# A change to a kernel

A Trainium2 kernel in raw Bass. Each change is traced through the code before it is run; then its result is given, and at the end why.

## The inputs

The reference program's inputs, by name, type and shape:

~~~text
x: float32 [8, 128, 512]
itok_B_1_7: int32 [8]
itok_Bx16_0_63: int32 [8, 16]
itok_B_207_1644: int32 [8]
L0_cond_weight: float32 [512, 512]
L0_cond_bias: float32 [512]
L0_cond_lora_a_weights: float32 [8, 16, 512]
L0_cond_lora_b_weights: float32 [8, 512, 16]
L0_cond_scaling_factors: float32 [8]
L0_attn_w_qkv: float32 [768, 512]
L0_attn_b_qkv: float32 [768]
L0_attn_w_dense: float32 [512, 512]
L0_attn_b_dense: float32 [512]
L0_cond2_Wq: float32 [4096, 512]
L0_cond2_Wk: float32 [1024, 512]
L0_cond2_Wv: float32 [1024, 512]
L0_cond2_Wo: float32 [512, 4096]
L0_cond2_q_norm_w: float32 [128]
L0_cond2_k_norm_w: float32 [128]
L0_cond2_k_cache: float32 [64, 32, 8, 128]
L0_cond2_v_cache: float32 [64, 32, 8, 128]
L0_ffn_W: float32 [512, 512]
L0_ffn_b: float32 [512]
L0_ffn_A: float32 [64, 512]
L0_ffn_B: float32 [512, 64]
L0_ffn_gate_w: float32 [4, 512]
L0_ffn_gate_b: float32 [4]
~~~

## The kernel

This version passes the check below. Parts that the changes do not touch are left out, as marked.

~~~python
from contextlib import ExitStack
import numpy as np
import concourse.bass as bass
from concourse import mybir
ALU = mybir.AluOpType
ACT = mybir.ActivationFunctionType
AX = mybir.AxisListType
F32 = mybir.dt.float32
F32R = mybir.dt.float32r
BF16 = mybir.dt.bfloat16
I32 = mybir.dt.int32
P = 128
B, S, D = 8, 128, 512
KT = D // P
H1, G1, D1 = 32, 8, 16
R1 = 16
C1 = 8
QKV1 = (H1 + 2 * G1) * D1
G, REP, HD = 8, 4, 128
PAGES, PSIZE, NPP = 64, 32, 16
L = PSIZE * NPP
LT = L // P
NT = LT + 1
QKV2 = (REP + 2) * HD
SCALE2 = 1.0 / float(np.sqrt(HD))
EPS = 1e-6
EARLY = 12
# ... lines 28 to 33 stand in the diff
MAXR, NR = 64, 4
W3 = D + NR + MAXR
def wait(eng, sem, value):
    if isinstance(value, int) and value <= 0:
        return
    eng.wait_ge(sem, value)
def hold(eng):
    eng.nop(nofuse=True)
def wide(ap, n):
    return ap.unsqueeze(2).broadcast_to([ap.shape[0], ap.shape[1], n])
def over(ap, n):
    return ap.unsqueeze(1).broadcast_to([ap.shape[0], n, ap.shape[1]])
def gather(sp, t, pages, kv_dram, gathered, n):
    page = sp.value_load(pages[0:1, n:n + 1], min_val=0, max_val=PAGES - 1)
    sp.dma_start(kv_dram[n // NPP, :, n % NPP], t["kv"][bass.ds(page, 1)].rearrange("a g n -> (a g) n")).then_inc(gathered, 16)
def phase1(nc, ctx, t, x1t_h, x1t_l, ident, consts, raw, raw_in, x1_dram, kv_dram, pages, gathered, ps):
    with ExitStack() as memory:
        sb = lambda n, s, d=F32: memory.enter_context(nc.sbuf_tensor("a_" + n, s, d))
        sem = lambda n: ctx.enter_context(nc.semaphore("a_" + n))
# ... lines 53 to 63 left out
        low = sb("low", [P, P])
# ... lines 65 to 107 left out
        pt_ps, pv_done = sem("pt_ps"), sem("pv_done")
        pt_sb = [sem("pt_sb_dve"), sem("pt_sb_act")]
        ri_sb, pn_sb, cxt_sb, zero_sb = sem("ri_sb"), sem("pn_sb"), sem("cxt_sb"), sem("zero_sb")
        de_ps, xb_sb, x1_sb, x1_out = sem("de_ps"), sem("xb_sb"), sem("x1_sb"), sem("x1_out")
# ... lines 112 to 123 left out
        def run_sync(sp, ahead):
# ... lines 125 to 130 left out
            def store(b):
                sp.wait_ge(x1_sb, b + 1)
                sp.dma_start(x1_dram[bass.ds(b, 1)].rearrange("b s d -> (b s) d"), x1[:, b % 2]).then_inc(x1_out, 16)
# ... lines 134 to 173 left out
        def run_tensor(pe, ahead):
# ... lines 175 to 182 left out
            def cond(a):
# ... lines 184 to 187 left out
                for o in range(KT):
# ... lines 189 to 193 left out
                    mm = pe.matmul(ps[:, M1, o * P:(o + 1) * P], lb[:, o * P:(o + 1) * P], low[:], start=False, stop=True)
# ... lines 195 to 222 left out
            def scores(b, half):
                if half == 0:
                    pe.wait_ge(qt_sb, b + 1)
                    pe.wait_ge(bd_sb, b + 1)
                wait(pe, masked, 8 * b + 4 * half)
                for k in (2 * half, 2 * half + 1):
                    cols = slice(k % 2 * 2 * P, (k % 2 + 1) * 2 * P)
                    for r in range(4):
                        rows = slice(ROWS * r, ROWS * (r + 1))
                        mm = pe.matmul(ps[:, SC[r], cols], qt[rows, k], bd[rows, k].rearrange("p j s -> p (j s)"),
                                       start=True, stop=True)
                        if k % 2 == 1:
                            mm.then_inc(sc_ps, 1)
            def turn_probs(b, c):
                pe.wait_ge(pn_sb, 8 * b + c + 1)
                wait(pe, pt_sb[(c + 1) % 2], 4 * b + (c + 1) // 2)
                for j in range(4):
                    mm = pe.transpose(ps[:, PT, j * P:(j + 1) * P], pr[:, c % 4, j], ident[:])
                mm.then_inc(pt_ps, 1)
# ... lines 242 to 274 left out
            def slot(b):
                if inside(b - 1):
                    turn_probs(b - 1, 6)
# ... lines 278 to 282 left out
                if inside(b - 1):
                    turn_probs(b - 1, 7)
                if inside(b):
                    scores(b, 1)
# ... lines 287 to 291 left out
                if inside(b):
                    turn_probs(b, 0)
# ... lines 294 to 298 left out
                if inside(b):
                    turn_probs(b, 1)
# ... lines 301 to 304 left out
                if inside(b):
                    turn_probs(b, 2)
                if inside(b - 1):
                    dense(b - 1)
                if inside(b):
                    turn_probs(b, 3)
# ... lines 311 to 317 left out
                if inside(b):
                    turn_probs(b, 4)
                if inside(b + 1):
                    scores(b + 1, 0)
                if b == LAST:
                    turn_next_k(Item(0, 0))
                if inside(b):
                    turn_probs(b, 5)
# ... lines 326 to 330 left out
        def run_scalar(act, ahead):
            def low_out(a):
# ... lines 333 to 336 left out
                act.activation(low[:], ps[:, M0, 0:P], ACT.Copy, scale=chosen[:, a:a + 1]).then_inc(low_sb, 1)
            def y_out(a):
# ... lines 339 to 343 left out
                for o in range(KT):
                    op = act.activation(yt[:, o], ps[:, M1, o * P:(o + 1) * P], ACT.Identity, bias=b_cond[:, o:o + 1])
                op.then_inc(yt_sb, 1)
            def qt_out(a):
                act.wait_ge(qt_ps, a + 1)
                wait(act, sc_ps, 8 * a)
                act.activation(qt[:].rearrange("p k s -> p (k s)"), ps[:, M1, :], ACT.Copy).then_inc(qt_sb, 1)
            def exponent(b, c):
                act.wait_ge(bias_sb, 8 * b + c + 1)
                wait(act, pt_ps, 8 * b + c - 3)
                for j in range(4):
                    h = 4 * c + j
                    op = act.activation(pr[:, c % 4, j], sm[:, c % 2, j], ACT.Exp, bias=nb[:, h:h + 1],
                                        scale=1.0 / D1, accum_out=rs[:, h:h + 1])
                op.then_inc(exp_done, 1)
            def probs_out(b, c):
                act.wait_ge(pt_ps, 8 * b + c + 1)
                wait(act, pv_done, b - 1)
                act.activation(pt[:, b % 2, c].rearrange("p j s -> p (j s)"), ps[:, PT, :], ACT.Copy).then_inc(pt_sb[1], 1)
            def context_out(d):
                act.wait_ge(pv_done, d + 1)
                wait(act, de_ps, d)
                act.activation(cxt[:].rearrange("p k s -> p (k s)"), ps[:, context_bank(d), :], ACT.Copy).then_inc(cxt_sb, 1)
            def x1_high(d):
                act.wait_ge(xt_ps, d + 1)
                act.activation(x1t_h[:, bass.ds(d, 1)].rearrange("p b k s -> p (b k s)"), ps[:, M0, :], ACT.Copy).then_inc(xh_sb, 1)
            next_q_weights, next_kv_weights, next_squares, next_kv, next_queries, next_cache_keys, next_keys, next_cache_values = ahead
            def slot(b):
                if inside(b + 1):
                    low_out(b + 1)
                if inside(b):
                    exponent(b, 0)
                    exponent(b, 1)
# ... lines 377 to 382 left out
                if inside(b):
                    exponent(b, 2)
                    exponent(b, 3)
                if b == LAST - 1:
                    next_q_weights(0, 0)
                if inside(b):
                    exponent(b, 4)
# ... lines 390 to 397 left out
                if inside(b):
                    exponent(b, 5)
# ... lines 400 to 403 left out
                if inside(b):
                    exponent(b, 6)
# ... lines 406 to 420 left out
                if inside(b):
                    exponent(b, 7)
# ... lines 423 to 433 left out
            act.activation(scrap[:], vz[:, 0, 0], ACT.Copy)
# ... lines 435 to 437 left out
        def run_vector(dve, ahead):
# ... lines 439 to 491 left out
            def probs_out(b, c):
                dve.wait_ge(pt_ps, 8 * b + c + 1)
# ... lines 494 to 499 left out
            def residual(d):
# ... lines 501 to 503 left out
                wait(dve, x1_out, 16 * (d - 1))
                dve.tensor_tensor(x1[:, d % 2], ps[:, M0, :], xb[:, d % 2], ALU.add).then_inc(x1_sb, 1)
            def x1_rest(d):
                dve.wait_ge(xh_sb, d + 1)
                dve.tensor_tensor(x1t_l[:, bass.ds(d, 1)].rearrange("p b k s -> p (b k s)"), ps[:, M0, :],
                                  x1t_h[:, bass.ds(d, 1)].rearrange("p b k s -> p (b k s)"), ALU.subtract).then_inc(xl_sb, 1)
# ... lines 510 to 649 left out
    return (run_sync, run_tensor, run_scalar, run_vector, run_gpsimd), (xl_sb, x1_out)
def tables(nc, ctx, memory, t, consts):
    mask_row, cw, sw = consts
    sb = lambda n, s, d=F32: memory.enter_context(nc.sbuf_tensor("t_" + n, s, d))
    sem = lambda n: ctx.enter_context(nc.semaphore("t_" + n))
# ... lines 655 to 679 left out
    def table_angles(dve):
# ... lines 681 to 685 left out
        then(dve, dve.tensor_scalar(turns[:], turns[:], 12582912.0, None, ALU.subtract))
# ... lines 687 to 712 left out
    sb = lambda n, s, d: ctx.enter_context(nc.sbuf_tensor(n, s, d))
    return (sb("mask_row", [P, B, NT * P], BF16),
            sb("cw", [P, B, 2, HD], F32), sb("sw", [P, B, 2, HD], F32))
class Item:
# ... lines 717 to 721 left out
    def before(self):
        if isinstance(self.n, int) and self.n == 0:
            return None
        return Item(self.g, self.b - 1) if self.b else Item(self.g - 1, B - 1)
    def exists(self):
        return not (isinstance(self.g, int) and self.g >= G)
def phase3(nc, ctx, t, ident, w_h, w_l, x1t_l, cw, sw, raw, hacc, x1_dram, out, ps, x1_out,
           k_ps, qab_sb, kab_sb, wql_sb, wkvl_sb, qtl_sb, knl_sb, mx_sb, pl_sb, h_sb):
    sb = lambda n, s, d=F32: ctx.enter_context(nc.sbuf_tensor("c_" + n, s, d))
    sem = lambda n: ctx.enter_context(nc.semaphore("c_" + n))
    NX = NR + MAXR
    DONE = G * B
    CUT = W3 // 2
    F, GL = (0, 2, 4), (7, 1, 5, 3, 1, 5, 3, 1)
# ... lines 736 to 738 left out
    lowt_of = lambda b: ps[:, LT if b else 3, 0:P]
    rows_of = lambda b: ps[:, F[b % 3], :]
    HT, LT = 6, 7
# ... lines 742 to 755 left out
    low = sb("low", [P, 2, 2, MAXR])
# ... lines 757 to 769 left out
    def load(sp):
# ... lines 771 to 774 left out
        sp.wait_ge(qab_sb, DONE)
        sp.wait_ge(kab_sb, DONE)
        sp.wait_ge(x1_out, 16 * B)
# ... lines 778 to 784 left out
    def turn(pe, b):
        wait(pe, htl_sb, b)
        if b == 0:
            pe.wait_ge(qtl_sb, DONE)
        pe.wait_ge(h_sb, REP * (DONE - B + b + 1))
# ... lines 790 to 799 left out
    def gate(pe, b):
        pe.wait_ge(htl_sb, b + 1)
        if b == 0:
            pe.wait_ge(wql_sb, KT * (G + 1))
            pe.wait_ge(wkvl_sb, G + 1)
            pe.wait_ge(knl_sb, DONE)
        if b == 1:
            pe.wait_ge(mx_sb, REP * DONE)
        if b == 2:
            pe.wait_ge(h_sb, REP * DONE)
        wait(pe, y_sb, b - 2)
        product(pe, b, second_of(b), slice(CUT, W3), True).then_inc(gl_ps, 1)
    def rest(pe, b):
# ... lines 813 to 824 stand in the diff
            pe.wait_ge(btl_sb, 1)
        pe.wait_ge(lowtl_sb, b + 1)
        for cols in (slice(0, CUT), slice(CUT, D)):
            pe.matmul(rows_of(b)[:, cols], lowt[:, b % 2], bt_h[:, cols], start=False, stop=False)
            mm = pe.matmul(rows_of(b)[:, cols], lowt[:, b % 2], bt_l[:, cols], start=False, stop=cols.stop == D)
        mm.then_inc(done_ps, 1)
    def batches(pe):
        rest(pe, 1)
        add_low_rank(pe, 0)
        turn(pe, 3)
        for b in range(2, B):
            gate(pe, b)
            low_rank(pe, b - 1)
# ... lines 838 to 843 left out
    def h_out(act, b):
        act.wait_ge(ht_ps, b + 1)
        wait(act, f_ps, b - 1)
        act.activation(flat(ht_h[b % 2]), ps[:, HT, :], ACT.Copy).then_inc(hth_sb, 1)
    def low_out(act, b):
        act.wait_ge(lowt_ps, b + 1)
        wait(act, done_ps, b - 1)
        act.activation(lowt[:, b % 2], lowt_of(b), ACT.Copy).then_inc(lowth_sb, 1)
    def split_b(act):
        act.wait_ge(weights_in, 32)
        act.activation(bt_h, bt, ACT.Copy).then_inc(bth_sb, 1)
# ... lines 855 to 859 left out
    def h_rest(dve, b):
        dve.wait_ge(hth_sb, b + 1)
        dve.tensor_tensor(flat(ht_l[b % 2]), ps[:, HT, :], flat(ht_h[b % 2]), ALU.subtract).then_inc(htl_sb, 1)
    def choose(dve, b):
# ... lines 864 to 877 left out
        for j in range(2):
            op = dve.scalar_tensor_tensor(out=low[:, k, j], in0=most[:, j], scalar=expert[:, k:k + 1], in1=gate_of(b)[:, NR:NX],
# ... lines 880 to 884 left out
    def low_rest(dve, b):
        dve.wait_ge(lowth_sb, b + 1)
        half = slice(MAXR, 2 * MAXR)
        dve.tensor_tensor(lowt[half, b % 2], lowt_of(b)[half], lowt[half, b % 2], ALU.subtract).then_inc(lowtl_sb, 1)
    def finish(dve, b):
        dve.wait_ge(done_ps, b + 1)
        dve.tensor_tensor(hacc[:, b], rows_of(b), hacc[:, b], ALU.add).then_inc(y_sb, 1)
    def rows_dve(dve):
        add_second(dve, 0)
        for b in range(1, B):
# ... lines 895 to 898 left out
            if b + 2 < B:
                h_rest(dve, b + 2)
        low_rest(dve, B - 1)
        finish(dve, B - 1)
    def prepare(pool):
        pool.wait_ge(bth_sb, 1)
        pool.tensor_tensor(bt_l, bt, bt_h, ALU.subtract).then_inc(btl_sb, 1)
# ... lines 906 to 909 left out
    return ((load_small, load, store), (turn, gate, rest, low_rank, batches), (h_out, split_b, rows_act),
            (h_rest, choose, rows_dve), prepare)
def phase2(nc, t, x1t_h, x1t_l, ident, consts, raw, raw_in, half, kv_dram, x1_dram, out, pages, gathered, ps, first_stage):
    mask_row, cw, sw = consts
    with ExitStack() as ctx:
        sb = lambda n, s, d=F32: ctx.enter_context(nc.sbuf_tensor("b_" + n, s, d))
        sem = lambda n: ctx.enter_context(nc.semaphore("b_" + n))
        (sync_first, tensor_first, scalar_first, vector_first, gpsimd_first), (xl_sb, x1_out) = first_stage
        SC, PT, OT, SM, PJQ, PJK = 0, 2, 4, 5, 6, 7
        OUT = (SM, OT, OT, SM)
        NK = NT * P
        CUT = NK // 2
# ... lines 922 to 924 left out
        cv = sb("cv", [P, LT, HD])
        squares_out = sb("squares_out", [P, REP + 1, HD])
        ra, rb = sb("ra", [P, REP, HD]), sb("rb", [P, REP, HD])
        ka, kb = sb("ka", [P, HD]), sb("kb", [P, HD])
        qt_h, qt_l = sb("qt_h", [P, 2, REP * P], F32R), sb("qt_l", [P, 2, REP * P], F32R)
        kt_h, kt_l = sb("kt_h", [P, 2, NK], F32R), sb("kt_l", [P, 2, NK], F32R)
        vn_h, vn_l = sb("vn_h", [P, 4, HD], F32R), sb("vn_l", [P, 4, HD], F32R)
        ss = sb("ss", [P, REP + 1])
        rstd = sb("rstd", [P, 4, REP + 1])
        v_h, v_l = sb("v_h", [P, 2, LT, HD], F32R), sb("v_l", [P, 2, LT, HD], F32R)
        sm = sb("sm", [P, 2, NK])
        pf = sb("pf", [P, 2, NK])
        mx, nb = sb("mx", [P, 2, REP]), sb("nb", [P, 2, REP])
        rs, ri = sb("rs", [P, 2, REP]), sb("ri", [P, 2, REP])
        p_h, p_l = sb("p_h", [P, NT, REP * P], F32R), sb("p_l", [P, NT, REP * P], F32R)
# ... lines 940 to 945 stand in the diff
        woh_sb, wol_sb = sem("woh_sb"), sem("wol_sb")
        k_ps, q_ps, qt_ps, kn_ps = sem("k_ps"), sem("q_ps"), sem("qt_ps"), sem("kn_ps")
        sc_ps, pt_ps, pv_ps, wo_ps = sem("sc_ps"), sem("pt_ps"), sem("pv_ps"), sem("wo_ps")
        qsq_sb, ksq_sb, vnh_sb, vnl_sb = sem("qsq_sb"), sem("ksq_sb"), sem("vnh_sb"), sem("vnl_sb")
        ms_sb, rstd_sb = sem("ms_sb"), sem("rstd_sb")
        qab_sb, qr_sb, kab_sb, kab2_sb, kr_sb = sem("qab_sb"), sem("qr_sb"), sem("kab_sb"), sem("kab2_sb"), sem("kr_sb")
        qth_sb, qtl_sb, kch_sb, kcl_sb = sem("qth_sb"), sem("qtl_sb"), sem("kch_sb"), sem("kcl_sb")
# ... lines 953 to 958 stand in the diff
        turned_row = flat_ps[:, PT * 512:PT * 512 + NK].rearrange("p (i s) -> p i s", s=P)
        def slots(eng, slot):
            def head(g):
                for b in range(B):
                    m = Item(g, b)
                    one, two = m.ahead(1), m.ahead(2)
                    slot(m, one if one.exists() else None, two if two.exists() else None, m.before())
            for g in range(G):
                head(g)
        def swapped(ap, h):
            return ap.rearrange("p (h t d) -> p h t d", h=h, t=2)[:, :, ::-1, :]
        def halves(ap, h):
            return ap.rearrange("p h (t d) -> p h t d", t=2)
        def kv_width(g):
            return W3 - D if isinstance(g, int) and g == G else QKV2 - D
        end = Item(G - 1, B - 1)
# ... lines 975 to 980 stand in the diff
            def chunk(g, c):
                if c < KT:
                    wait(sp, wol_sb, KT * (g - 1) + c + 1)
                else:
                    wait(sp, wql_sb, KT * (g + 1))
                    wait(sp, wkvl_sb, g + 1)
                if isinstance(g, int) and g == G:
                    src = t["w3"][c:c + 1]
                else:
                    src = t["w2"][bass.ds(g, 1), c] if c < KT else t["wo2"][bass.ds(g, 1), c - KT]
                sp.dma_start(raw[:, c % KT, 0:src.shape[-1]], src.rearrange("g p n -> (g p) n")).then_inc(raw_in[c % KT], 16)
            def rows(m):
                wait(sp, kcl_sb, m.n)
                keys = kv_dram[m.b, m.g, :, 0:HD * PSIZE].rearrange("j (d s) -> d j s", d=HD)
                sp.dma_start(ck[:].rearrange("p (j s) -> p j s", s=PSIZE), keys).then_inc(ck_in, 16)
                wait(sp, vcl_sb, m.n)
# ... lines 997 to 1003 stand in the diff
                    rows(two)
                if two and two.g == 0 and two.b in (2, 3, 4, 5):
                    first = EARLY * B + 2 * TAIL + ITEM * (two.b - 2)
                    for n in range(first, first + ITEM):
                        gather(sp, t, pages, kv_dram, gathered, n)
                if m and m.b == 3:
                    for c in range(KT):
                        chunk(m.g + 1, c)
                if m and m.b == 7 and one:
                    for c in range(KT, 2 * KT):
                        chunk(m.g + 1, c)
            def first_out_weights():
                for c in range(KT, 2 * KT):
# ... lines 1017 to 1024 left out
        def _(pe):
# ... lines 1026 to 1050 left out
                mm.then_inc(qt_ps, 1)
            def turn_new(m):
                pe.wait_ge(kr_sb, m.n + 1)
                pe.transpose(ps[:, PJK, 0:P], ka[:], ident[:]).then_inc(kn_ps, 1)
            def scores(m, h):
                k = m.b % 2
                if h == 0:
                    pe.wait_ge(qtl_sb, m.n + 1)
                    pe.wait_ge(kcl_sb, m.n + 1)
                    pe.wait_ge(knl_sb, m.n + 1)
                wait(pe, mx_sb, REP * m.n + h)
                q = slice(h * P, (h + 1) * P)
                for bank, place, keys in ((SC, slice(LEAD, 512), slice(0, CUT)), (SC + 1, slice(0, CUT), slice(CUT, NK))):
                    mm = three(ps[:, bank, place], (qt_h[:, k, q], qt_l[:, k, q]), (kt_h[:, k, keys], kt_l[:, k, keys]))
# ... lines 1065 to 1071 stand in the diff
            def value_pairs(m):
                k = m.b % 2
                return [(v_h[:, k, i], v_l[:, k, i], i) for i in range(LT)] + [(vn_h[:, m.b % 4], vn_l[:, m.b % 4], LT)]
# ... lines 1075 to 1086 stand in the diff
            def out(m, h):
                if h == 0:
                    if m.n == 0:
                        pe.wait_ge(xl_sb, B)
                    pe.wait_ge(ol_sb, m.n + 1)
                    pe.wait_ge(wol_sb, KT * (m.g + 1))
                    wait(pe, h_sb, REP * m.n)
                if h == 2:
                    pe.wait_ge(h_sb, REP * m.n + 2)
                tile = slice(h * P, (h + 1) * P)
# ... lines 1097 to 1146 stand in the diff
            low_rows(pe, 0)
            for h in range(REP):
                out(end, h)
            batches(pe)
        @block.scalar
        def _(act):
            def q_weights(g, c):
                if c == 0:
                    wait(act, q_ps, B * g)
                act.wait_ge(raw_in[c], 16 * (2 * g + 1))
                act.activation(w_h[:, c, 0:D], raw[:, c, 0:D], ACT.Copy).then_inc(wqh_sb, 1)
            def kv_weights(g):
                wait(act, k_ps, B * g)
                cols = slice(D, D + kv_width(g))
                act.activation(w_h[:, :, cols], raw[:, :, cols], ACT.Copy).then_inc(wkvh_sb, 1)
            def out_weights(g, c):
                act.wait_ge(raw_in[c], 16 * (2 * g + 2))
                wait(act, wo_ps, REP * B * g)
                act.activation(wo_h[:, c], raw[:, c, 0:D], ACT.Copy).then_inc(woh_sb, 1)
# ... lines 1166 to 1171 left out
            def new_kv(m):
# ... lines 1173 to 1175 left out
                wait(act, pv_ps, m.n - 3)
                act.activation(vn_h[:, m.b % 4], ps[:, PJK, HD:2 * HD], ACT.Copy).then_inc(vnh_sb, 1)
            def queries(m):
                act.wait_ge(qt_ps, m.n + 1)
                wait(act, sc_ps, REP * (m.n - 1))
                act.activation(qt_h[:, m.b % 2], ps[:, PJQ, :], ACT.Copy).then_inc(qth_sb, 1)
            def cache_keys(m):
                act.wait_ge(ck_in, 16 * (m.n + 1))
                wait(act, sc_ps, REP * (m.n - 1))
                act.activation(kt_h[:, m.b % 2, 0:L], ck[:], ACT.Copy).then_inc(kch_sb, 1)
            def new_keys(m):
                act.wait_ge(kn_ps, m.n + 1)
                act.activation(kt_h[:, m.b % 2, L:], ps[:, PJK, 0:P], ACT.Copy).then_inc(knh_sb, 1)
            def cache_values(m):
# ... lines 1190 to 1212 stand in the diff
                    high(last, 3)
                if m.n == end.n:
# ... lines 1215 to 1252 stand in the diff
            slots(act, slot)
            high(end, 3)
            h_out(act, 2)
            split_b(act)
            output(end)
            rows_act(act)
        @block.vector
        def _(dve):
            def rope_products(m):
                dve.wait_ge(qsq_sb, m.n + 1)
                wait(dve, qt_ps, m.n)
                q = ps[:, PJQ, :]
                dve.tensor_tensor(ra[:], q.rearrange("p (h d) -> p h d", h=REP), over(cw[:, m.b, 0], REP), ALU.mult)
                sines = sw[:, m.b, 0].rearrange("p (t d) -> p t d", t=2).unsqueeze(1).broadcast_to([P, REP, 2, HD // 2])
                dve.tensor_tensor(halves(rb[:], REP), swapped(q, REP), sines, ALU.mult).then_inc(qab_sb, 1)
            def new_values(m):
                dve.wait_ge(vnh_sb, m.n + 1)
                dve.tensor_tensor(vn_l[:, m.b % 4], ps[:, PJK, HD:2 * HD], vn_h[:, m.b % 4], ALU.subtract).then_inc(vnl_sb, 1)
# ... lines 1271 to 1276 left out
            def queries(m):
                dve.wait_ge(qth_sb, m.n + 1)
                dve.tensor_tensor(qt_l[:, m.b % 2], ps[:, PJQ, :], qt_h[:, m.b % 2], ALU.subtract).then_inc(qtl_sb, 1)
            def new_keys(m):
                dve.wait_ge(knh_sb, m.n + 1)
                dve.tensor_tensor(kt_l[:, m.b % 2, L:], ps[:, PJK, 0:P], kt_h[:, m.b % 2, L:], ALU.subtract).then_inc(knl_sb, 1)
            def maxima(m, h):
                k = m.b % 2
                dve.wait_ge(sc_ps, REP * m.n + h + 1)
                wait(dve, exp_sb, REP * m.n + h - 1)
                hold(dve)
                dve.tensor_tensor_reduce(sm[:, h % 2], score_row, mask_row[:, m.b], 1.0, MASKED, ALU.add, ALU.max,
                                         mx[:, k, h:h + 1]).then_inc(mx_sb, 1)
            def bias(m, h):
                k = m.b % 2
                dve.wait_ge(rstd_sb, m.n + 1)
                dve.wait_ge(mx_sb, REP * m.n + h + 1)
                dve.scalar_tensor_tensor(out=nb[:, k, h:h + 1], in0=mx[:, k, h:h + 1], scalar=-1.0,
                                         in1=rstd[:, m.b % 4, h:h + 1], op0=ALU.mult, op1=ALU.mult).then_inc(nb_sb, 1)
# ... lines 1296 to 1303 stand in the diff
                dve.wait_ge(oh_sb, m.n + 1)
                dve.tensor_tensor(o_l[:], ps[:, OT, :], o_h[:], ALU.subtract).then_inc(ol_sb, 1)
            def accumulate(m, h):
                dve.wait_ge(wo_ps, REP * m.n + h + 1)
                if h == 0:
                    dve.wait_ge(ri_sb, m.n + 1)
                wait(dve, h_sb, REP * m.n + h)
                hold(dve)
                share = ri[:, m.b % 2, h:h + 1]
                if m.g == 0 and h == 0:
                    dve.tensor_scalar(hacc[:, m.b], ps[:, OUT[h], :], share, None, ALU.mult).then_inc(h_sb, 1)
                    return
                dve.scalar_tensor_tensor(out=hacc[:, m.b], in0=ps[:, OUT[h], :], scalar=share, in1=hacc[:, m.b],
# ... lines 1317 to 1364 stand in the diff
            def low_kv_weights(g):
                dve.wait_ge(wkvh_sb, g + 1)
                cols = slice(D, D + kv_width(g))
                dve.tensor_tensor(w_l[:, :, cols], raw[:, :, cols], w_h[:, :, cols], ALU.subtract).then_inc(wkvl_sb, 1)
# ... lines 1369 to 1374 stand in the diff
            output(end)
            for h in range(REP):
                accumulate(end, h)
            rows_dve(dve)
        @block.gpsimd
        def _(pool):
            def q_weights(g, cs):
                for c in cs:
                    pool.wait_ge(wqh_sb, KT * g + c + 1)
                    pool.tensor_tensor(w_l[:, c, 0:D], raw[:, c, 0:D], w_h[:, c, 0:D], ALU.subtract).then_inc(wql_sb, 1)
            def kv_weights(g):
                pool.wait_ge(wkvh_sb, g + 1)
                cols = slice(D, D + kv_width(g))
                pool.tensor_tensor(w_l[:, :, cols], raw[:, :, cols], w_h[:, :, cols], ALU.subtract).then_inc(wkvl_sb, 1)
            def out_weights(g, c):
                pool.wait_ge(woh_sb, KT * g + c + 1)
                pool.tensor_tensor(wo_l[:, c], raw[:, c, 0:D], wo_h[:, c], ALU.subtract).then_inc(wol_sb, 1)
            def rms(m):
                pool.wait_ge(ksq_sb, m.n + 1)
                wait(pool, exp_sb, REP * (m.n - 3))
# ... lines 1395 to 1398 left out
                pool.tensor_tensor(r, r, half[:], ALU.pow).then_inc(rstd_sb, 1)
            def rope_queries(m):
                pool.wait_ge(qab_sb, m.n + 1)
                pool.tensor_tensor(ra[:], ra[:], rb[:], ALU.add).then_inc(qr_sb, 1)
            def rope_keys(m):
                pool.wait_ge(kab_sb, m.n + 1)
                pool.wait_ge(rstd_sb, m.n + 1)
                pool.tensor_tensor(ka[:], ka[:], kb[:], ALU.add).then_inc(kab2_sb, 1)
                pool.wait_ge(kab2_sb, m.n + 1)
                hold(pool)
                pool.tensor_scalar(ka[:], ka[:], rstd[:, m.b % 4, REP:REP + 1], None, ALU.mult).then_inc(kr_sb, 1)
            def cache_values(m):
                pool.wait_ge(vch_sb, m.n + 1)
                pool.tensor_tensor(v_l[:, m.b % 2], cv[:], v_h[:, m.b % 2], ALU.subtract).then_inc(vcl_sb, 1)
# ... lines 1413 to 1443 stand in the diff
    kv_dram = nc.dram_tensor("kv_of_batch", [B, G, NPP, 2 * HD * PSIZE], F32).ap()
    with ExitStack() as ctx:
        sb = lambda n, s, d=F32: ctx.enter_context(nc.sbuf_tensor(n, s, d))
        ident = sb("ident", [P, P])
        raw = sb("raw", [P, KT, QKV2])
        pages = sb("pages", [1, B * NPP], I32)
        gathered = ctx.enter_context(nc.semaphore("gathered"))
        raw_in = [ctx.enter_context(nc.semaphore(f"raw_in{c}")) for c in range(KT)]
        ps = ctx.enter_context(nc.psum_tensor("ps", [P, 8, 512], F32))
        x1t_h = sb("x1t_h", [P, B, KT, P], F32R)
        x1t_l = sb("x1t_l", [P, B, KT, P], F32R)
        half = sb("half", [P, REP + 1])
        consts = phase2_consts(nc, ctx)
# ... lines 1457 to 1496 left out
    t["norms"] = f(np.broadcast_to(np.stack([i["L0_cond2_q_norm_w"], i["L0_cond2_k_norm_w"]]), (P, 2, HD)))
    w3 = np.concatenate([i["L0_ffn_W"], i["L0_ffn_gate_w"], i["L0_ffn_A"]])
    t["w3"] = f(w3.T.reshape(KT, P, W3))
    t["bt"] = f(np.concatenate([i["L0_ffn_B"].T, i["L0_ffn_B"].T]))
    t["b_ffn"] = f(np.broadcast_to(i["L0_ffn_b"], (P, D)))
    t["b_gate"] = f(np.broadcast_to(i["L0_ffn_gate_b"], (P, NR)))
    t["first"] = f(np.broadcast_to(NR - arange(NR), (P, NR)))
    keeps = np.array([NR - min(j for j in range(NR) if RANKS[j] > r) for r in range(MAXR)], np.float32)
    t["most"] = f(np.broadcast_to(keeps, (P, 2, MAXR)))
    turned = i["L0_cond2_k_cache"].transpose(0, 2, 3, 1).reshape(PAGES, G, HD * PSIZE)
    values = i["L0_cond2_v_cache"].transpose(0, 2, 1, 3).reshape(PAGES, G, PSIZE * HD)
    t["kv"] = f(np.concatenate([turned, values], -1))
    return t
# ... lines 1510 to 1516 stand in the diff
    out = nc.dram_tensor("out", [B, S, D], F32, kind="ExternalOutput").ap()
    build_program(nc, t, out)
    got = run_bass_kernel_spmd(nc, [{f"in_{name}": a for name, a in arrays.items()}], core_ids=[0])
    return got.results[0]["out"]
~~~

## The check

Each version is built for the chip and then run in the instruction-level simulator with its race detector on. The run must end, and the outputs must be finite and agree with the reference within bounds. A version can fail by a data race, a semaphore race, a deadlock, NaN or inf, wrong values, a read of memory that it has not written, or a refusal by the build. The simulator fills memory that was never written with NaN and refuses most reads of bytes that still belong to an earlier tile.

## Change 1, to the kernel above

~~~diff
--- before.py
+++ after.py
@@ -28,6 +28,9 @@
 TAIL = 8
 ITEM = 4
 LAST = B - 1
+BY_DMA = (0, 1)
+BY_PE = (2, 3)
+QUAD = 32
 MASKED = -1e30
 TWO_PI = (6.28125, 0.0019350051879882812, 3.019916050e-07)
 RANKS = (8, 16, 32, 64)
@@ -813,12 +816,12 @@
         if b == 0:
             pe.wait_ge(mx_sb, REP * DONE)
         if b == 1:
-            pe.wait_ge(pl_sb, REP * DONE)
+            pe.wait_ge(pl_sb, len(BY_PE) * DONE)
         product(pe, b, first_of(b), slice(0, CUT), False).then_inc(f_ps, 1)
     def low_rank(pe, b):
         pe.wait_ge(low_sb, b + 1)
         if b == 0:
-            pe.wait_ge(pl_sb, REP * DONE)
+            pe.wait_ge(pl_sb, len(BY_PE) * DONE)
         pe.transpose(lowt_of(b), flat(low[:, b % 2]), ident[:]).then_inc(lowt_ps, 1)
     def add_low_rank(pe, b):
         if b == 0:
@@ -940,6 +943,8 @@
         o_h, o_l = sb("o_h", [P, REP * P], F32R), sb("o_l", [P, REP * P], F32R)
         wo_h, wo_l = sb("wo_h", [P, REP, D], F32R), sb("wo_l", [P, REP, D], F32R)
         hacc = sb("hacc", [P, B, D])
+        blk = sb("blk", [P, len(BY_DMA), NK])
+        moved = sb("moved", [P, len(BY_DMA), NK])
         const_sb = sem("const_sb")
         ck_in, cv_in = sem("ck_in"), sem("cv_in")
         wqh_sb, wql_sb, wkvh_sb, wkvl_sb = sem("wqh_sb"), sem("wql_sb"), sem("wkvh_sb"), sem("wkvl_sb")
@@ -953,6 +958,8 @@
         knh_sb, knl_sb, vch_sb, vcl_sb = sem("knh_sb"), sem("knl_sb"), sem("vch_sb"), sem("vcl_sb")
         mx_sb, nb_sb, exp_sb, ri_sb = sem("mx_sb"), sem("nb_sb"), sem("exp_sb"), sem("ri_sb")
         ph_sb, pl_sb = sem("ph_sb"), sem("pl_sb")
+        blk_sb, blk_out, moved_in = sem("blk_sb"), [sem(f"blk_out{h}") for h in BY_DMA], [sem(f"moved_in{h}") for h in BY_DMA]
+        mh_sb, ml_sb = sem("mh_sb"), sem("ml_sb")
         oh_sb, ol_sb, h_sb = sem("oh_sb"), sem("ol_sb"), sem("h_sb")
         flat_ps = ps[:].rearrange("p a b -> p (a b)")
         score_row = flat_ps[:, SC * 512 + LEAD:SC * 512 + LEAD + NK]
@@ -975,6 +982,13 @@
         sp_ffn, pe_ffn, act_ffn, dve_ffn, pool_ffn = phase3(
             nc, ctx, t, ident, w_h, w_l, x1t_l, cw, sw, raw, hacc, x1_dram, out, ps, x1_out,
             k_ps, qab_sb, kab_sb, wql_sb, wkvl_sb, qtl_sb, knl_sb, mx_sb, pl_sb, h_sb)
+        blocks_dram = nc.dram_tensor("blocks_of_probs", [len(BY_DMA), P, NK], F32).ap()
+        def by_quadrant(ap):
+            return ap.rearrange("p (c t j) -> p c t j", c=LT, j=QUAD)
+        def by_tile(ap):
+            return ap.rearrange("p (t c j) -> p c t j", c=LT, j=QUAD)
+        def blocks_of(ap):
+            return ap.rearrange("p t (a j) -> p a t j", a=LT)
         block = ctx.enter_context(nc.Block())
         @block.sync
         def _(sp):
@@ -997,7 +1011,24 @@
                 for q in range(LT):
                     rows_of = kv_dram[m.b, m.g, :, HD * PSIZE:].rearrange("(t q) (s d) -> q s t d", q=LT, d=HD)[q]
                     sp.dma_start(cv[q * PSIZE:(q + 1) * PSIZE], rows_of).then_inc(cv_in, 16)
+            def blocks_away(m, h):
+                d = BY_DMA.index(h)
+                sp.wait_ge(blk_sb, len(BY_DMA) * m.n + d + 1)
+                wait(sp, moved_in[d], 16 * LT * m.n)
+                sp.dma_start(blocks_dram[d], blk[:, d]).then_inc(blk_out[d], 16)
+            def blocks_back(m, h):
+                d = BY_DMA.index(h)
+                sp.wait_ge(blk_out[d], 16 * (m.n + 1))
+                wait(sp, ml_sb, len(BY_DMA) * (m.n - 1) + d + 1)
+                for c in range(LT):
+                    rows_of = blocks_dram[d].rearrange("(a i) (c n) -> c i a n", a=LT, c=LT)[c]
+                    sp.dma_start(moved[c * QUAD:(c + 1) * QUAD, d].rearrange("p (a n) -> p a n", a=LT), rows_of).then_inc(moved_in[d], 16)
             def slot(m, one, two, last):
+                if m:
+                    blocks_away(m, 0)
+                    blocks_back(m, 0)
+                    blocks_away(m, 1)
+                    blocks_back(m, 1)
                 if two and two.g == 0 and two.b == 6:
                     sp.wait_ge(gathered, 16 * NPP * B)
                 if two:
@@ -1065,7 +1096,7 @@
                 mm.then_inc(sc_ps, 1)
             def turn_probs(m, h):
                 pe.wait_ge(exp_sb, REP * m.n + h + 1)
-                wait(pe, pl_sb, REP * m.n + h)
+                wait(pe, pl_sb, len(BY_PE) * m.n + BY_PE.index(h))
                 for i in range(NT):
                     mm = pe.transpose(turned_row[:, i], pf[:, h % 2, i * P:(i + 1) * P], ident[:])
                 mm.then_inc(pt_ps, 1)
@@ -1075,12 +1106,14 @@
             def values_of_highs(m):
                 wait(pe, h_sb, REP * m.n - 1)
                 pe.wait_ge(vcl_sb, m.n + 1)
-                pe.wait_ge(ph_sb, REP * (m.n + 1))
+                pe.wait_ge(ph_sb, len(BY_PE) * (m.n + 1))
+                pe.wait_ge(mh_sb, len(BY_DMA) * (m.n + 1))
                 for h, l, i in value_pairs(m):
                     pe.matmul(ps[:, OT, :], h, p_h[:, i], start=i == 0, stop=False)
                     pe.matmul(ps[:, OT, :], l, p_h[:, i], start=False, stop=False)
             def values_of_lows(m):
-                pe.wait_ge(pl_sb, REP * (m.n + 1))
+                pe.wait_ge(pl_sb, len(BY_PE) * (m.n + 1))
+                pe.wait_ge(ml_sb, len(BY_DMA) * (m.n + 1))
                 for h, l, i in value_pairs(m):
                     mm = pe.matmul(ps[:, OT, :], h, p_l[:, i], start=False, stop=i == LT)
                 mm.then_inc(pv_ps, 1)
@@ -1097,50 +1130,45 @@
                 three(ps[:, OUT[h], :], (o_h[:, tile], o_l[:, tile]), (wo_h[:, h], wo_l[:, h])).then_inc(wo_ps, 1)
             turn_rows, gate_rows, rest_rows, low_rows, batches = pe_ffn
             def slot(m, one, two, last):
-                if last:
-                    turn_probs(last, 3)
+                before = last.before() if last else None
                 if one:
                     turn_q(one)
-                if m:
-                    scores(m, 1)
+                scores(m, 1)
+                if before:
+                    out(before, 2)
+                    out(before, 3)
+                scores(m, 2)
                 if last:
                     values_of_highs(last)
+                scores(m, 3)
+                if last:
                     values_of_lows(last)
-                if m:
-                    scores(m, 2)
-                    turn_probs(m, 0)
+                if one:
+                    turn_new(one)
                 if two:
                     project_q(two)
                 if m.n == end.n:
                     gate_rows(pe, 0)
                 if m.n == end.n - 1:
                     turn_rows(pe, 0)
-                if m:
-                    turn_probs(m, 1)
-                if one:
-                    turn_new(one)
-                if m:
-                    scores(m, 3)
+                turn_probs(m, 2)
                 if last:
                     out(last, 0)
                     out(last, 1)
-                if m:
-                    turn_probs(m, 2)
                 if one:
                     scores(one, 0)
-                if last:
-                    out(last, 2)
-                    out(last, 3)
                 if two:
                     project_kv(two)
                 if m.n == end.n - 1:
                     turn_rows(pe, 1)
                 if m.n == end.n:
                     rest_rows(pe, 0)
+                turn_probs(m, 3)
             tensor_first(pe, (project_q, project_kv, turn_q, turn_new, scores))
             slots(pe, slot)
-            turn_probs(end, 3)
             turn_rows(pe, 2)
+            out(end.before(), 2)
+            out(end.before(), 3)
             gate_rows(pe, 1)
             values_of_highs(end)
             values_of_lows(end)
@@ -1190,23 +1218,40 @@
                 act.wait_ge(cv_in, 16 * LT * (m.n + 1))
                 wait(act, pv_ps, m.n - 1)
                 act.activation(v_h[:, m.b % 2], cv[:], ACT.Copy).then_inc(vch_sb, 1)
+            def turned_by_dve(h):
+                return sum(other <= h for other in BY_DMA)
+            def turned_by_pe(h):
+                return sum(other <= h for other in BY_PE)
             def exponent(m, h):
                 act.wait_ge(nb_sb, REP * m.n + h + 1)
-                wait(act, pt_ps, REP * m.n + h - 1)
+                if h < 2:
+                    wait(act, blk_sb, len(BY_DMA) * (m.n - 1) + turned_by_dve(h + 2))
+                    wait(act, pt_ps, len(BY_PE) * (m.n - 1) + turned_by_pe(h + 2))
+                else:
+                    wait(act, blk_sb, len(BY_DMA) * m.n + turned_by_dve(h - 2))
+                    wait(act, pt_ps, len(BY_PE) * m.n + turned_by_pe(h - 2))
                 if h == 0:
                     wait(act, ri_sb, m.n - 1)
                 act.activation(pf[:, h % 2], sm[:, h % 2], ACT.Exp, bias=nb[:, m.b % 2, h:h + 1],
                                scale=rstd[:, m.b % 4, h:h + 1], accum_out=rs[:, m.b % 2, h:h + 1]).then_inc(exp_sb, 1)
             def high(m, h):
-                act.wait_ge(pt_ps, REP * m.n + h + 1)
+                act.wait_ge(pt_ps, len(BY_PE) * m.n + BY_PE.index(h) + 1)
                 wait(act, pv_ps, m.n)
                 act.activation(p_h[:, :, h * P:(h + 1) * P], turned_row, ACT.Copy).then_inc(ph_sb, 1)
+            def high_moved(m, h):
+                d = BY_DMA.index(h)
+                act.wait_ge(moved_in[d], 16 * LT * (m.n + 1))
+                wait(act, pv_ps, m.n)
+                act.activation(blocks_of(p_h[:, :, h * P:(h + 1) * P]), moved[:, d].rearrange("p (a t j) -> p a t j", a=LT, j=QUAD),
+                               ACT.Copy).then_inc(mh_sb, 1)
             def output(m):
                 act.wait_ge(pv_ps, m.n + 1)
                 wait(act, wo_ps, REP * m.n)
                 act.activation(o_h[:], ps[:, OT, :], ACT.Copy).then_inc(oh_sb, 1)
             h_out, split_b, rows_act = act_ffn
             def slot(m, one, two, last):
+                if m.n == 0:
+                    exponent(m, 0)
                 if one:
                     new_kv(one)
                 if last:
@@ -1215,38 +1260,34 @@
                     h_out(act, 1)
                 if one:
                     queries(one)
-                if m and m.b == 6:
+                if m.b == 6:
                     kv_weights(m.g + 1)
-                if m and m.b == 1:
+                if m.b == 1:
                     out_weights(m.g, 0)
                     out_weights(m.g, 1)
-                if m:
-                    exponent(m, 0)
-                    exponent(m, 1)
-                if m and m.b == 1:
+                exponent(m, 1)
+                if m.b == 1:
                     out_weights(m.g, 2)
                     out_weights(m.g, 3)
+                exponent(m, 2)
                 if one:
+                    cache_keys(one)
                     cache_values(one)
+                exponent(m, 3)
                 if last:
                     output(last)
-                if m:
-                    high(m, 0)
-                if one:
-                    cache_keys(one)
-                if m:
-                    exponent(m, 2)
-                    high(m, 1)
+                high_moved(m, 0)
                 if one:
                     new_keys(one)
                 if m.n == end.n - 1:
                     h_out(act, 0)
                 if two:
                     squares(two)
-                if m:
-                    high(m, 2)
-                    exponent(m, 3)
-                if m and m.b == 5:
+                high(m, 2)
+                high_moved(m, 1)
+                if one:
+                    exponent(one, 0)
+                if m.b == 5:
                     for c in range(KT):
                         q_weights(m.g + 1, c)
             scalar_first(act, (q_weights, kv_weights, squares, new_kv, queries, cache_keys, new_keys, cache_values))
@@ -1296,8 +1337,13 @@
             def invert(m):
                 dve.wait_ge(exp_sb, REP * (m.n + 1))
                 dve.reciprocal(ri[:, m.b % 2], rs[:, m.b % 2]).then_inc(ri_sb, 1)
+            def turn_blocks(m, h):
+                d = BY_DMA.index(h)
+                dve.wait_ge(exp_sb, REP * m.n + h + 1)
+                wait(dve, blk_out[d], 16 * m.n)
+                dve.transpose(by_quadrant(blk[:, d]), by_tile(pf[:, h % 2])).then_inc(blk_sb, 1)
             def low(m, h):
-                dve.wait_ge(ph_sb, REP * m.n + h + 1)
+                dve.wait_ge(ph_sb, len(BY_PE) * m.n + BY_PE.index(h) + 1)
                 cols = slice(h * P, (h + 1) * P)
                 dve.tensor_tensor(p_l[:, :, cols], turned_row, p_h[:, :, cols], ALU.subtract).then_inc(pl_sb, 1)
             def output(m):
@@ -1317,48 +1363,46 @@
                                          op0=ALU.mult, op1=ALU.add).then_inc(h_sb, 1)
             h_rest, choose, rows_dve = dve_ffn
             def slot(m, one, two, last):
+                before = last.before() if last else None
+                if m.n == 0:
+                    bias(m, 0)
                 if last:
                     low(last, 3)
-                if m:
-                    bias(m, 0)
-                    maxima(m, 1)
                 if one:
                     new_values(one)
-                if m:
-                    bias(m, 1)
+                maxima(m, 1)
+                bias(m, 1)
+                if before:
+                    accumulate(before, 2)
+                turn_blocks(m, 0)
+                maxima(m, 2)
+                bias(m, 2)
+                if before:
+                    accumulate(before, 3)
                 if m.n == end.n:
                     h_rest(dve, 1)
                 if one:
                     queries(one)
+                turn_blocks(m, 1)
+                maxima(m, 3)
+                bias(m, 3)
                 if last:
                     invert(last)
-                if m:
-                    maxima(m, 2)
-                    bias(m, 2)
-                    low(m, 0)
                 if last:
                     output(last)
-                if m:
-                    low(m, 1)
                 if one:
                     new_keys(one)
-                if m:
-                    maxima(m, 3)
-                    bias(m, 3)
+                if m.n == end.n - 1:
+                    h_rest(dve, 0)
+                if two:
+                    rope_products(two)
+                low(m, 2)
                 if last:
                     accumulate(last, 0)
                     accumulate(last, 1)
-                if two:
-                    rope_products(two)
-                if m.n == end.n - 1:
-                    h_rest(dve, 0)
-                if m:
-                    low(m, 2)
                 if one:
                     maxima(one, 0)
-                if last:
-                    accumulate(last, 2)
-                    accumulate(last, 3)
+                    bias(one, 0)
             def low_weights(g, c):
                 dve.wait_ge(wqh_sb, KT * g + c + 1)
                 dve.tensor_tensor(w_l[:, c, 0:D], raw[:, c, 0:D], w_h[:, c, 0:D], ALU.subtract).then_inc(wql_sb, 1)
@@ -1369,6 +1413,8 @@
             vector_first(dve, (rope_products, new_values, queries, new_keys, maxima, low_weights, low_kv_weights))
             slots(dve, slot)
             low(end, 3)
+            accumulate(end.before(), 2)
+            accumulate(end.before(), 3)
             choose(dve, 0)
             h_rest(dve, 2)
             invert(end)
@@ -1413,31 +1459,40 @@
             def cache_keys(m):
                 pool.wait_ge(kch_sb, m.n + 1)
                 pool.tensor_tensor(kt_l[:, m.b % 2, 0:L], ck[:], kt_h[:, m.b % 2, 0:L], ALU.subtract).then_inc(kcl_sb, 1)
+            def low_moved(m, h):
+                d = BY_DMA.index(h)
+                pool.wait_ge(mh_sb, len(BY_DMA) * m.n + d + 1)
+                pool.tensor_tensor(blocks_of(p_l[:, :, h * P:(h + 1) * P]), moved[:, d].rearrange("p (a t j) -> p a t j", a=LT, j=QUAD),
+                                   blocks_of(p_h[:, :, h * P:(h + 1) * P]), ALU.subtract).then_inc(ml_sb, 1)
             def slot(m, one, two, last):
-                if m and m.b == 1:
+                if m.b == 1:
                     out_weights(m.g, 0)
                 if one:
                     rms(one)
-                if m and m.b == 1:
+                if m.b == 1:
                     out_weights(m.g, 1)
                 if one:
                     rope_keys(one)
-                if m and m.b == 1:
+                if last:
+                    low_moved(last, 1)
+                if m.b == 1:
                     out_weights(m.g, 2)
                     out_weights(m.g, 3)
                 if one:
                     cache_keys(one)
                     cache_values(one)
-                if m and m.b == 6:
+                low_moved(m, 0)
+                if m.b == 6:
                     kv_weights(m.g + 1)
                 if two:
                     rope_queries(two)
-                if m and m.b == 5:
+                if m.b == 5:
                     q_weights(m.g + 1, range(KT))
             pool.memset(half[:], -0.5).then_inc(const_sb, 1)
             pool.wait_ge(const_sb, 1)
             gpsimd_first(pool, (q_weights, kv_weights, rope_queries, rms, rope_keys, cache_keys, cache_values))
             slots(pool, slot)
+            low_moved(end, 1)
             pool_ffn(pool)
 def build_program(nc, t, out):
     x1_dram = nc.dram_tensor("x1", [B, S, D], F32).ap()
@@ -1510,7 +1565,7 @@
 def kernel(**inputs):
     import concourse.bacc as bacc
     from concourse.bass_utils import run_bass_kernel_spmd
-    nc = bacc.Bacc("TRN2", target_bir_lowering=False, num_devices=1)
+    nc = bacc.Bacc("TRN2", target_bir_lowering=False, num_devices=1, dynamic_dma_scratch_size=4096)
     arrays = host_arrays(**{name: np.asarray(a) for name, a in inputs.items()})
     t = {name: nc.dram_tensor(f"in_{name}", a.shape, mybir.dt.from_np(a.dtype), kind="ExternalInput").ap()
          for name, a in arrays.items()}
~~~

### Trace

1. The hunks, in order.
- Constants `BY_DMA = (0, 1)`, `BY_PE = (2, 3)`, `QUAD = 32`.
- `rest` and `low_rank` (phase 3): waits on `pl_sb` drop from 4·64 to 2·64.
- SBUF: `blk` and `moved`, each [128, 2, 640] F32. Semaphores `blk_sb`, `blk_out[2]`, `moved_in[2]`, `mh_sb`, `ml_sb`.
- DRAM `blocks_dram` [2, 128, 640] and three view helpers.
- SP: `blocks_away` and `blocks_back` at the head of each slot.
- PE: `turn_probs` only for heads 2 and 3 (banks 2 and 3); waits on `mh_sb`, `ml_sb`; `out(·,2)` and `out(·,3)` move one slot later (banks 4, 5).
- ACT: new waits in `exponent`, new `high_moved`, and `exponent(one, 0)` is issued early.
- DVE: `turn_blocks`, `low` for heads 2 and 3, accumulates 2 and 3 one slot later, `bias(one, 0)` early.
- Pool: `low_moved`. Kernel: `dynamic_dma_scratch_size=4096`.

2. Does the block route produce the same transpose? `by_tile` reads pf column t·128+c·32+j, with t=5, c=4, j=32, total 640. The Vector transpose turns 32×32 blocks, so `blk[32a+j, c, t, i] = pf[32a+i, t·128+c·32+j]`. The DMA for c takes `"(a i) (c n) -> c i a n"`, shape [32, 4, 160], into `moved[c*QUAD:(c+1)*QUAD, d]`, also [32, 4, 160]. So `moved[32c+j, a, t, i]` holds pf[32a+i, t·128+32c+j]. `blocks_of(p_h[...])` puts it at row 32c+j, tile t, column h·128+32a+i. That is the full transpose. The partition step sits in dim 0 on the SBUF side; the blocking over a is on the DRAM side.

3. Operand legality. The Trainium skill's Vector page allows only 32×32 blocks into SBUF, which is what is asked. Pool touches only `moved`, `p_h` and `p_l`, all SBUF. `low_moved` has three free dims, as do the `halves(rb[:], REP)` operands, and its F32R output matches the dtype of `w_l`. All new compute operands start at partition 0. Whether the builder accepts the four-dim view in `dve.transpose` is not shown.

4. Space. `blk` and `moved` take 2·640·4 = 5120 bytes each, 10240 together. If the usual carveout is 16384 bytes, the new 4096 frees 12288. The net is 2048 bytes less. No Pool DMA appears in the printed lines.

5. Is `pf` overwritten early? `exponent(m,0)` waits `blk_sb` ≥ 2(n-1)+2 and `pt_ps` ≥ 2(n-1)+1, so head 2 of the last item has been turned. `exponent(m,1)` waits `pt_ps` ≥ 2n, head 3. `exponent(m,2)` waits `blk_sb` ≥ 2n+1 and `exponent(m,3)` 2n+2. For n=0 the first two values are 0 and below, skipped. For n=63, heads 0 and 1 need 126 blocks turned. In each case one of the counts names the reader of the same half.

6. `blk`, DRAM and `moved`. `turn_blocks` waits `blk_out[d]` ≥ 16n, so the last DMA has read `blk`. `blocks_away` waits `moved_in[d]` ≥ 64n, so all four reads of DRAM are complete before it is rewritten. `blocks_back` waits `blk_out[d]` ≥ 16(n+1) for the write to land, and `ml_sb` ≥ 2(n-1)+d+1. Pool increments in the order (0,0), (0,1), (1,0), so n=1, d=1 gives 2, exactly item 0's head 1. ACT's read of `moved` precedes Pool's through `mh_sb`.

7. Can four DMAs sharing `moved_in[d]` meet a wait too soon? Every wait is at 64(n+1) or 64n, the sum of all issued. The next four are issued only after `ml_sb`, which follows ACT's wait. No partial count is waited for.

8. `p_h` and `p_l`. `high_moved` waits `pv_ps` ≥ n, all value products of item n-1. `low_moved` follows `mh_sb`. PE reads highs after `ph_sb` ≥ 2(n+1) and `mh_sb` ≥ 2(n+1), lows after `pl_sb` and `ml_sb` likewise. All five tiles and four heads are covered.

9. Banks 4 and 5 with delayed outs, slot m. `out(m-2,2)` writes bank 4 after `h_sb` ≥ 4(m-2)+2, so accumulate 1 has read it and accumulate 0 has read bank 5. `values_of_highs(m-1)` waits `h_sb` ≥ 4(m-1)-1, which is accumulate(m-2,2). `out(m-1,0)` waits 4(m-1), accumulate(m-2,3). Delayed outs read `o_h`; ACT `output(m-1)` waits `wo_ps` ≥ 4(m-1), all four outs of m-2. `o_l` follows through `oh_sb`.

10. Does the new group overwrite `wo_h` early? In slot (g,1) `out_weights` waits `wo_ps` ≥ 32g, which needs `out((g-1,7),3)`. PE issues that in the same slot after `scores(m,1)`, whose wait on `mx_sb` was met by `maxima(one,0)` a slot earlier. ACT waits there before `exponent(m,1)`, and nothing ahead of that out needs exponent 1. No cycle.

11. `ri`, `rs`, `nb`. `invert(m-1)` replaces item m-3's `ri`, whose accumulates ended in slot m-1: there DVE waits `h_sb` ≥ 4(m-2) before accumulate(m-2,0). `exponent(one,0)` waits `ri_sb` ≥ m, that is invert(m-1), which read the same `rs` half. `bias(one,0)` comes after `maxima(one,0)`, which waits `exp_sb` ≥ 4m+3, past exponent(m-1,0).

12. Deadlock in a middle slot. DVE `maxima(m,1)`, `turn_blocks(m,0)` and `maxima(m,2)` need exponent(m,0) from the previous slot. ACT exponent 1 frees `maxima(m,3)`, exponent 2 needs `turn_blocks(m,0)`. `cache_values(one)` waits `pv_ps` ≥ m, needing `low_moved(last,1)`; Pool reaches it after `rope_keys(one)`, fed by early DVE work. `high_moved(m,0)` waits SP, whose `rows` of the slot before needed Pool's caches of item m, finished in slot m-1. `turn_probs(m,3)` needs `low(m,2)`, behind `rope_products(two)`, needing `project_q(two)`, earlier on PE. SP's `back(m,1)` needs `low_moved(last,1)`, before SP's `rows(two)` needs `cache_keys(one)`; Pool has that order too.

13. The ends. Item 0: `bias(0,0)` and `exponent(0,0)` are issued at m.n == 0. Tail: PE `out(62,2)` needs `h_sb` ≥ 250, from slot 63. DVE runs `low(63,3)`, accumulates 62's heads 2 and 3, then `choose`. `values_of_highs(63)` needs 251. Pool's `low_moved(end,1)` raises `ml_sb` to 128. `turn_rows(2)` needs `h_rest(1)`, in slot 63. Phase 3's 2·64 = 128 on `pl_sb` equals the final count and guards banks 2 and 3. Several tail lines and the waits of `project_q` and `project_kv` are left out.

14. Weighing. Layout, counts and slot order close in all printed lines. The riskiest new access is `blocks_back` writing `moved` over item n-1's data, closed by `wait(sp, ml_sb, len(BY_DMA) * (m.n - 1) + d + 1)`. What remains is builder acceptance of the four-dim transpose and the smaller scratch, and unseen lines. The forecast is a pass.

Verdict before the run: it passes the check (chance of passing: 80 in 100).

### Result

The version failed with a data race.

~~~text
RaceCondition: Single-core race (core 0)
WRITE(b_blk) without proper synchronization with prior op READ(a_x1) that updates a_x1_out to 112, but this WRITE only waited on a_x1_out >= 96. The prior op is SDMA packets on HWDGE queue of SP (qSPDynamicHW) engines 0,1,2,3,4,5,6,7,8,9,10,11,12,13,14,15 (#153 on engine 0).
Prior Instruction I-1580 :  SP DMACopy wait:S[a_x1_sb]>=7 out=[dt.float32@x1_set+393216:[[512, 128], [1, 512]]] in=[dt.float32@a_x1_set:[[1024, 128], [1, 512]]] queue=qSPDynamicHW mode=Copy oob_is_err=True cce_op=AluOpType.bypass single_packet=False ant_dge_precooked=True  update:S[a_x1_out]+=16
Current Instruction I-17994 : DVE StreamTranspose wait:S[b_exp_sb]>=1 out=[dt.float32@b_blk_set:[[1280, 128], [1, 640]]] in=[dt.float32@b_pf_set:[[1280, 128], [32, 4], [128, 5], [1, 32]]]  update:S[b_blk_sb]++1
~~~

## Trying a fix

The message sets the DVE transpose's write of `b_blk` against an SP DMA's read of `a_x1`. Phase 1's SBUF tensors are scoped to `with ExitStack() as memory`, so the new `blk` takes bytes that `x1` held. The DMA waits `a_x1_sb` >= 7, so it is `store(6)`, and its completion brings `x1_out` to 7·16 = 112. DVE's last `x1_out` wait is in `residual(7)`: 16·(7-1) = 96, which covers stores 0 to 5. `turn_blocks(Item 0, head 0)` adds only `exp_sb` >= 1; its `blk_out` wait is skipped. The repair must await all 8 stores, 16·B = 128, before the first write of `blk`. A wait there also covers `moved`: SP writes it only after `blk_sb` and `blk_out`, both behind that transpose.

~~~diff
--- before.py
+++ after.py
@@ -1342,4 +1342,6 @@
                 dve.wait_ge(exp_sb, REP * m.n + h + 1)
                 wait(dve, blk_out[d], 16 * m.n)
+                if m.n == 0 and h == 0:
+                    dve.wait_ge(x1_out, 16 * B)
                 dve.transpose(by_quadrant(blk[:, d]), by_tile(pf[:, h % 2])).then_inc(blk_sb, 1)
             def low(m, h):
~~~

At 128 every store of `x1` has finished reading, and later writes of `blk` follow on DVE. No space or count changes. The wait could deadlock if `store(7)` were issued after SP's first `blocks_away`; it is likely in `sync_first`, ahead of the slots. The larger risk is a hidden fault: `moved`, or phase 3 tensors shifted by 10240 bytes, may cover other phase 1 data with an unawaited reader, and the later slots have not been checked. Chance of passing: 75 in 100.

The patched version passed the check.

The pass confirms that the wait at item 0 removes the reported race and meets no deadlock; it was not run on a chip. That `store(7)` precedes `blocks_away` on SP was a guess at left-out lines, which the pass bears out. The patch cures the fault and keeps the whole change. It gives up the overlap of the first transpose with the last stores of `x1`. The run does not show whether `moved` needed the order.

## Why change 1 failed

A write to reused bytes must be ordered after the earlier owner's last read, and for a DMA read a wait for the count its completion brings gives that order, if no other DMA in flight on that semaphore can fill the count. The message supplies the rule. What kept these bytes safe before the change is not shown. On a chip the harm is unclear: overwriting before the read would corrupt x1, but nothing printed shows whether the read can still be under way when the transpose writes. The Trainium skill's DMA page makes the full semaphore count the available ordering.

The trace in hindsight. No step visited the place. Step 6 checks `blk` only against its own later reuse: "`turn_blocks` waits `blk_out[d]` ≥ 16n, so the last DMA has read `blk`". At n=0 that wait vanishes, and the bytes were assumed to have no earlier owner. Step 4 counted bytes without asking whose they had been. Step 14 is false where it calls `blocks_back` writing `moved` the riskiest new access and says that counts and order close in all printed lines: the first write to `blk` was the open one. Step 12 is also wrong, without bearing on the race, in that `maxima(m,1)` needs exponent(m,0): it waits `exp_sb` ≥ 4m, which exponent(m-1,3) brings.

The missing order could be found in the printed code, though the exact placement of `blk` could not. The only printed wait for `16 * B` on `x1_out` before the patch is on SP in phase 3's `load`, far later than the first transpose. The patched version puts that count on DVE at item 0.

Step 4's "The net is 2048 bytes less" is badly worded: 12288 freed against 10240 added leaves 2048 bytes more room.

To carry over. When a change adds a buffer to a phase that reuses an earlier phase's memory, check that its first write is ordered, directly or through other waits, after the last accesses of the earlier buffers on the same bytes, DMA reads by final stores included. A reuse wait that is skipped at item 0 gives no such protection.
